# A change to a kernel

A Trainium2 kernel in raw Bass. Each change is traced through the code before it is run; then its result is given, and at the end why.

## The inputs

From the reference program:

~~~python
kernel_name = 'mk_recurrent_d2_jaxref_r8_9a9610'
~~~

The reference program's inputs, by name, type and shape:

~~~text
L0_attn_x: float32 [8, 512, 128]
L0_attn_W_dq: float32 [64, 128]
L0_attn_W_uq: float32 [128, 64]
L0_attn_W_dkv: float32 [64, 128]
L0_attn_W_uk: float32 [128, 64]
L0_attn_W_uv: float32 [128, 64]
L0_attn_W_o: float32 [128, 128]
L0_ffn_w1: float32 [8, 128, 64]
L0_ffn_b1: float32 [8, 64]
L0_ffn_w2: float32 [8, 64, 128]
L0_ffn_b2: float32 [8, 128]
L0_ffn_centroids: float32 [8, 128]
L0_ffn_w_route: float32 [8, 128]
L1_attn_Wk: float32 [64, 128]
L1_attn_bk: float32 [64]
L1_attn_Wv: float32 [128, 128]
L1_attn_bv: float32 [128]
L1_attn_Wq: float32 [64, 128]
L1_attn_bq: float32 [64]
L1_attn_gamma: float32 [128]
L1_attn_beta: float32 [128]
L1_ffn_weight: float32 [128, 128]
~~~

## The kernel

This version passes the check below. Parts that the changes do not touch are left out, as marked.

~~~python
from contextlib import ExitStack
import concourse.bass as bass
from concourse import mybir
ALU = mybir.AluOpType
ACT = mybir.ActivationFunctionType
F32 = mybir.dt.float32
BF16 = mybir.dt.bfloat16
AX_X = mybir.AxisListType.X
P = 128
HEADS, HD = 16, 8
EXPERTS, HID = 8, 64
DS = 64
VK = 128 + DS
LR = 0.01
LN_EPS = 1e-5
NORM_EPS = 1e-12
# ... lines 17 to 26 stand in the diff
UNITS = 10
ONES = 1 + 0x3F80 / 2 ** 23
LEVELS = 7
SQ = 32
IN_SQUARE = 4
A_PIECES = ("xnt", "q", "k", "logits", "gt", "m_rows0", "h0", "h1", "h2", "h3", "v", "gb0", "gb1", "gb2", "gb3", "m_rows1", "out")
C0_PIECES = ("c_xn2t", "c_kt", "c_vk", "c_gram", "lev_a1", "lev_a2", "lev_a3", "lev_a4", "lev_a5", "lev_a6",
             "lev_d1", "lev_d2", "lev_d3", "lev_d4", "lev_d5", "c_u0", "c_u1", "c_u2", "c_u3", "c_r1", "c_r2", "c_r3", "c_y0", "c_y1", "c_y2")
# ... lines 35 to 71 left out
PLAN_SECOND = ("load_x", "ln1_stats", "ln1_rstd", "ln1_norm", "xnt", "q", "k", "stacks0", "stacks1")
PLAN_NEXT = ("rn", "logits", "gates", "gate_norm", "gt", "h0", "h1", "h2", "h3", "gelu", "v", "m_parts0", "m_rows0", "m_parts1")
# ... lines 74 to 76 left out
class SecondLayer:
    TILES3, TILES2 = 10, 5
    def __init__(self, tiles3, tiles2, vk, squares, small, banks):
# ... lines 80 to 83 left out
        self.diag, self.inv_sq, self.invT_sq, self.a_sq = (squares4[:, n, :].rearrange("p (i c) -> p i c", c=SQ) for n in range(4))
# ... lines 85 to 91 left out
class Seq:
    def __init__(self, c):
        self.c, self.parity = c, c % 2
    def count(self, per, k):
        return self.c * per + k
def head_of(grp, hh):
    return FH * (grp // FILLS) + FILLS * hh + grp % FILLS
def iteration(second, nxt, cur, prev, older, plan=PLAN):
    for step in range(1 + max(at[0] for at in plan)):
        for u in range(UNITS):
            if step < GROUPS:
                yield "unit", (cur, nxt, step, u)
            for name in plan.get((step, u), []):
                if name.startswith("fill"):
                    yield "fill", (int(name.removeprefix("fill")),)
# ... lines 107 to 110 left out
                of = second if name in PLAN_SECOND else nxt if name in PLAN_NEXT else \
                    cur if name in PLAN_CURRENT or name.startswith("last:") else older if name in PLAN_OLDER else prev
                name = name.removeprefix("last:").removeprefix("prev:")
                if of is not None:
                    yield name, (of, step) if name in ("pv0", "pv1") else (of, step - 1) if name in ("pv2", "yt") else (of,)
# ... lines 116 to 125 left out
def numbers(pieces, last_apart=False):
    table, count = {}, [0, 0]
    for piece, at in schedule():
        if piece in pieces:
            own = int(last_apart and at[0].c == SEQUENCES - 1)
            table[at[0].c, piece] = count[own]
# ... lines 132 to 138 left out
def two_layers(nc, x_in, W_dq, W_uq, W_dkv, W_uk, W_uv, W_o, w1_in, b1_in, w2_in, b2_in, cent_in, route_in,
               Wk_in, bk_in, Wv_in, bv_in, Wq_in, bq_in, gamma_in, beta_in, sign_in, out):
    SEQS, TOK, D = x_in.shape
    NT = TOK // P
    QL = W_dq.shape[0]
    KVL = W_dkv.shape[0]
    NC = EXPERTS * HID // P
    assert D == P and NT == 4 and SEQS == SEQUENCES and NC == 4
    with ExitStack() as ctx:
        def sb(name, shape, dt=F32):
            return ctx.enter_context(nc.sbuf_tensor(name, shape, dt))
# ... lines 150 to 153 left out
        ps_s = psum("ps_s", [P, 2, 512])
        ps_e = psum("ps_e", [P, 2, 512])
# ... lines 156 to 160 left out
        identb = sb("identb", [P, P], BF16)
        negmask = sb("negmask", [P, P], BF16)
        eye_sq = sb("eye_sq", [P, SQ])
        low_sq = sb("low_sq", [P, SQ])
        up_sq = sb("up_sq", [P, IN_SQUARE, SQ])
        strict = sb("strict", [P, P])
        pick = sb("pick", [MAXROW, NC, P], BF16)
# ... lines 168 to 173 stand in the diff
        uqT = sb("uqT", [QL, P])
        oT = sb("oT", [P, P])
        wqeT = sb("wqeT", [P, P])
        keffT = sb("keffT", [KVL, P])
        veff = sb("veff", [KVL, P])
        w_q = sb("w_q", [P, P])
        w_k = sb("w_k", [P, P])
# ... lines 181 to 192 left out
        b2p = sb("b2p", [MAXROW, PARTS, P], BF16)
# ... lines 194 to 204 left out
        qst = [sb(f"qst{p}", [P, HEADS, TOK], BF16) for p in range(2)]
        kst = [sb(f"kst{p}", [P, HEADS, TOK], BF16) for p in range(2)]
        vaug = sb("vaug", [P, NT, HEADS, 32])
# ... lines 208 to 212 left out
        xnT = [sb(f"xnT{p}", [P, TOK]) for p in range(2)]
# ... lines 214 to 216 left out
        parts = [sb(n, [P, PARTS, TOK], BF16) for n in ("qparts", "kparts")]
        rest = [xn[:, :, :].rearrange("p i d -> p (i d)"), sb("krest", [P, TOK])[:, :]]
# ... lines 219 to 229 left out
        gparts = sb("gparts", [P, NT, PARTS, QUAD], BF16)
        gT = sb("gT", [MAXROW, TOK], BF16)
        hid = sb("hid", [P, NC, TOK])
        tG = sb("tG", [P, TOK])
        cand = sb("cand", [P, NT, HEADS, 3])
        nm = sb("nm", [P, NT, HALF_HEADS])
        nmrest = sb("nmrest", [P, NT, HALF_HEADS])
# ... lines 237 to 242 stand in the diff
        def tile3(t):
            return t.rearrange("p (i d) -> p i d", i=NT)
        small = (stats, mv, vare, rstd)
        body = SecondLayer([tile3(sb(f"second{n}", [P, TOK])[:, :]) for n in range(SecondLayer.TILES3)],
                           [sb(f"second_flat{n}", [P, TOK])[:, :] for n in range(SecondLayer.TILES2)],
                           sb("vk", [P, NT, VK])[:, :, :], [sb(n, [P, P])[:, :] for n in ("rhs", "u_sb", "state")], small,
                           (ps_c0[:, :], ps_c1[:, :]))
        done = [t[:, 2 * n:2 * n + 2, :].bitcast(F32) for t in (qst[0], kst[0]) for n in range(HEADS // 2)]
        small = [[None, sb(f"last_{n}", shape)] for n, shape in (
            ("stats", [P, NT, 6]), ("mv", [P, NT, 2]), ("vare", [P, 2, NT]), ("rstd", [P, 2, NT]))]
        last = SecondLayer([t.rearrange("p a (x d) -> p (a x) d", d=P) for t in done[:SecondLayer.TILES3]],
                           [t.rearrange("p a c -> p (a c)") for t in done[SecondLayer.TILES3:SecondLayer.TILES3 + SecondLayer.TILES2]],
                           parts[0][:, :, :].rearrange("p r q -> p (r q)").bitcast(F32).rearrange("p (i d) -> p i d", i=NT),
                           [rest[1][:, P * n:P * n + P] for n in range(3)], small, (ps_s[:, 0, :], ps_s[:, 1, :]))
# ... lines 257 to 263 stand in the diff
        s_filled s_emptied e_filled e_emptied
        stats0 stats1 mv0 mv1 var0 var1 rstd0 rstd1 norm0 norm1 norm2
        ss_ready ssm_ready rn_ready hi_ready mid_ready parts_ready
        cos_ready top_ready keep_ready dlt_ready ex_ready gm_ready gsum_ready grec_ready gate_ready
        ghi_ready grest_ready gmid_ready gparts_ready gelu_ready tg_ready
        nm_ready mhi_ready mrest_ready mmid_ready mparts_ready
        rden_ready attg_ready x1_ready y3_filled early_ready sy_ready
        diag_ready dtmp_ready inv1_ready invt_ready pair_ready blocks_ready turned_ready tf_ready syg_ready out_ready""".split()
        S = {n: sem(n) for n in names}
        second_names = """c0_filled c0_emptied c1_filled c1_emptied stats1 mv1 var1 rstd1 norm1 norm2
        diag_ready dtmp_ready inv1_ready invt_ready pair_ready blocks_ready turned_ready tf_ready syg_ready out_ready stored""".split()
        body.S = S
        last.S = {n: sem("last_" + n) for n in second_names}
# ... lines 277 to 283 left out
        def half_bank(bank, lv, a):
            return bank[:, :].rearrange("p (i n a w) -> p i n a w", i=NT, a=2, w=1 << lv)[:, :, :, a, :]
        def bcast(ap, axis, n):
            ap = ap.unsqueeze(axis)
            shape = list(ap.shape)
            shape[axis] = n
            return ap.to_broadcast(shape)
        def run(pieces):
            for name, at in schedule():
                if name in pieces:
                    pieces[name](*at)
# ... lines 295 to 303 left out
        late_loads = [
            (nat["o"][:, :], W_o), (nat["uv"][:, :], W_uv), (nat["wk"][:, :], Wk_in), (nat["wq"][:, :], Wq_in), (nat["wv"][:, :], Wv_in),
            (nat["sg"][:, :], sign_in)]
        zero_loads = [(b2f[QUAD * r + EXPERTS * n:QUAD * r + EXPERTS * (n + 1), :], b2_in) for r in range(PARTS) for n in range(PARTS)] + [
            (vecs[0:NC, :], b1_in.rearrange("(c a) f -> c (a f)", a=2)), (vecs[NC:NC + 1, :], row(gamma_in)),
            (vecs[NC + 1:NC + 2, :], row(beta_in)), (vecs[NC + 2:NC + 3, DS:P], row(bk_in)), (vecs[NC + 3:NC + 4, DS:P], row(bq_in)),
            (vkrow[:, 0:P], row(bv_in)), (vkrow[:, P:P + DS], row(bk_in))]
        Q_LOADED, K_LOADED, LATE_LOADED = 16 * len(q_loads), 16 * len(k_loads), 16 * len(late_loads)
# ... lines 312 to 323 stand in the diff
            def dram(view, b):
                return view[b.c]
            def load_residual(b):
                after(sp, S["x1_ready"], b.count(1, 0))
                sp.dma_start(x_res[:, :, :], dram(x_view, b)).then_inc(S["res_loaded"], 16)
            def load_x(b):
                sp.wait_ge(S["parts_ready"], b.count(2, -1))
                sp.dma_start(xn[:, :, :], dram(x_view, b)).then_inc(S["x_loaded"], 16)
            def write_parts(b, n):
                after(sp, S[f"stack_loaded1_{b.parity}"], 16 * STACK_DMAS * (b.c // 2))
                for r, ready in enumerate(("hi_ready", "mid_ready", "parts_ready")):
                    sp.wait_ge(S[ready], b.count(2, n + 1))
                    to = (q_scratch[b.parity][:, r], k_scratch[b.parity][r])[n]
                    sp.dma_start(to.rearrange("d h q -> h d q"), parts[n][:, r, :]).then_inc(S["scratch_written"], 16)
            def load_stacks(b, half):
                heads = slice(HALF_HEADS * half, HALF_HEADS * (half + 1))
                span = slice(HALF_HEADS * TOK * half, HALF_HEADS * TOK * (half + 1))
# ... lines 341 to 352 stand in the diff
                after(sp, S["mrow_loaded"], b.count(32, 16 * half))
                sp.dma_start(max_scratch, mrow[:, :]).then_inc(S["mscratch_written"], 16)
                sp.wait_ge(S["mscratch_written"], b.count(32, 16 * half + 16))
                sp.dma_start(qst[b.parity][PAIRS:SROWS, HALF_HEADS * half:HALF_HEADS * (half + 1), :].rearrange("r h q -> r (h q)"),
                             max_scratch.rearrange("(r h) q -> r h q", r=PARTS)[:, 0:HALF_HEADS, :].rearrange("r h q -> r (h q)"),
                             max_dma_last_dim=4096).then_inc(S["mrow_loaded"], 16)
# ... lines 359 to 367 stand in the diff
                    return store_last(b, slice(NT - 1, NT), 2)
                sp.wait_ge(r.S["out_ready"], o.count(1, 1))
                sp.dma_start(dram(out_view, b), r.out_sb[:, :, :]).then_inc(r.S["stored"], 16)
            def store_last(b, tiles, n):
                sp.wait_ge(last.S["out_ready"], n)
                sp.dma_start(dram(out_view, b)[:, tiles, :], last.out_sb[:, tiles, :]).then_inc(last.S["stored"], 16)
            run({"gb0": load_residual, "load_x": load_x, "q": lambda b: write_parts(b, 0), "k": lambda b: write_parts(b, 1),
                     "stacks0": lambda b: load_stacks(b, 0), "stacks1": lambda b: load_stacks(b, 1),
                     "m_rows0": lambda b: m_rows(b, 0), "m_rows1": lambda b: m_rows(b, 1), "late_loads": load_late, "c_out": c_out,
                     "early_out": lambda b: store_last(b, slice(0, NT - 1), 1)})
            sp.wait_ge(body.S["stored"], 16 * (SEQS - 1))
            sp.wait_ge(last.S["stored"], 32)
        @block.gpsimd
        def _(pool):
            g = nc.gpsimd
            steps = [0]
            def chain(ins):
                steps[0] += 1
                ins.then_inc(S["mask_step"], 1)
                pool.wait_ge(S["mask_step"], steps[0])
            chain(g.memset(b2f[:, :], 0.0))
            chain(g.memset(vecs[:, :], 0.0))
            chain(g.memset(vkrow[:, :], 0.0))
            g.memset(halfpow[:, :, :], -0.5).then_inc(S["small_zeroed"], 1)
            chain(g.memset(ident[:, :], 0.0))
            chain(g.affine_select(out=ident[:, :], in_=ident[:, :], compare_op=ALU.not_equal, fill=1.0, base=0,
                                  pattern=[[-1, P]], channel_multiplier=1))
            chain(g.tensor_copy(identb[:, :], ident[:, :]))
# ... lines 396 to 405 stand in the diff
                chain(g.memset(cand[:, :, :, :], -3e38))
                chain(g.memset(mparts[:, :, :, :], 0.0))
                chain(g.memset(gparts[:, :, :, :], 0.0))
                g.memset(gT[:, :], 0.0).then_inc(S["const_ready"], 1)
            def centroids():
                pool.wait_ge(S["cent_ss_ready"], 1)
                chain(g.tensor_scalar(cent_rn[:, 0:1], cent_ss[:, :], NORM_EPS * NORM_EPS, None, ALU.max))
                g.tensor_tensor(cent_rn[:, 1:2], cent_rn[:, 0:1], halfpow[0:EXPERTS, 0, 0:1], ALU.pow).then_inc(S["cent_rn_ready"], 1)
            def masks():
                chain(g.memset(vaug[:, :, :, :], 0.0))
                for odd in range(FILLS):
                    chain(g.memset(vaug[:, :, odd:HEADS:FILLS, FW * odd + HD:FW * odd + HD + 1], 1.0))
                chain(g.memset(pick[:, :, :], 0.0))
                for r in range(PARTS):
                    chain(g.affine_select(out=pick[:, :, :].rearrange("p c (a f) -> p c a f", a=2),
                                          in_=pick[:, :, :].rearrange("p c (a f) -> p c a f", a=2),
                                          compare_op=ALU.not_equal, fill=1.0, base=-EXPERTS * r,
                                          pattern=[[-2, NC], [-1, 2], [0, HID]], channel_multiplier=1))
                pool.sem_inc(S["masks_ready"], 1)
            def masks2():
                chain(g.memset(strict[:, :], 1.0))
                chain(g.affine_select(out=strict[:, :], in_=strict[:, :], compare_op=ALU.is_gt, fill=0.0, base=0,
                                      pattern=[[1, P]], channel_multiplier=-1))
                full = body.hn
                low = full[:, 0, :].rearrange("p (n a) -> p n a", a=2)[:, :, 0]
                chain(g.memset(full[:, :, :], 0.0))
                chain(g.memset(low, 1.0))
                chain(g.affine_select(out=low, in_=low, compare_op=ALU.is_equal, fill=0.0, base=-1,
                                      pattern=[[-2, P // 2]], channel_multiplier=1))
                for n in range(P // SQ):
                    sq = slice(SQ * n, SQ * n + SQ)
                    chain(g.tensor_copy(low_sq[sq, :], full[sq, 0, sq]))
                    chain(g.tensor_copy(eye_sq[sq, :], ident[sq, sq]))
                chain(g.memset(full[:, :, :], 0.0))
                for lv in range(1, IN_SQUARE + 1):
# ... lines 441 to 443 left out
                    chain(g.memset(second, 1.0))
                    chain(g.affine_select(out=second, in_=second, compare_op=ALU.is_ge, fill=0.0, base=0,
                                          pattern=[[-2 * w, nb], [0, w]], channel_multiplier=1))
                    chain(g.affine_select(out=second, in_=second, compare_op=ALU.is_ge, fill=0.0, base=w - 1,
                                          pattern=[[2 * w, nb], [0, w]], channel_multiplier=-1))
                for n in range(P // SQ):
                    sq = slice(SQ * n, SQ * n + SQ)
                    chain(g.tensor_copy(up_sq[sq, :, :], full[sq, :, sq]))
                chain(g.memset(body.invT, 0.0))
                chain(g.memset(body.inv_lo, 0.0))
# ... lines 454 to 480 left out
            def gates(b):
                pool.wait_ge(S["gate_ready"], b.count(1, 1))
                def rows(n):
                    return gparts[:, :, :, EXPERTS * n:EXPERTS * (n + 1)]
                g.tensor_copy(rows(0), bcast(gate[:, :, :], 2, PARTS)).then_inc(S["ghi_ready"], 1)
# ... lines 486 to 488 left out
                g.tensor_copy(rows(1), bcast(grest[:, :, :], 2, PARTS)).then_inc(S["gmid_ready"], 1)
                pool.wait_ge(S["gmid_ready"], b.count(1, 1))
                g.tensor_tensor(rows(2), bcast(grest[:, :, :], 2, PARTS), rows(1), ALU.subtract).then_inc(S["gparts_ready"], 1)
            def m_parts(b, half):
                H = HALF_HEADS
# ... lines 494 to 505 left out
            def x1_piece(b):
                p = b.parity
# ... lines 508 to 515 left out
            def c_gram(b):
                r, o = second_layer(b)
                pool.wait_ge(r.S["diag_ready"], o.count(P // SQ, P // SQ))
                g.tensor_tensor(r.a_sq, r.diag, bcast(low_sq[:, :], 1, NT), ALU.mult).then_inc(r.S["dtmp_ready"], 1)
                pool.wait_ge(r.S["dtmp_ready"], o.count(1, 1))
                g.tensor_tensor(r.inv_sq, bcast(eye_sq[:, :], 1, NT), r.a_sq, ALU.subtract).then_inc(r.S["inv1_ready"], 1)
                g.tensor_tensor(r.pair_up[:, 0, :, :], r.diag, bcast(up_sq[:, 0, :], 1, NT), ALU.mult).then_inc(r.S["pair_ready"], 1)
                more = IN_SQUARE - 1
                g.tensor_tensor(r.pair_up[:, 1:, :, :], bcast(r.diag, 1, more), bcast(up_sq[:, 1:, :], 2, NT), ALU.mult)\
                    .then_inc(r.S["pair_ready"], 1)
            def c_out(b):
# ... lines 527 to 536 left out
                g.tensor_tensor(r.out_sb[:, :, :], x1[b.parity][:, :, :], r.syg[:, :, :], ALU.add).then_inc(r.S["out_ready"], 1)
            def c_ffn(b):
# ... lines 539 to 545 left out
                g.tensor_tensor(last.out_sb[:, :, :], x1[b.parity][:, :, :], last.syg[:, :, :], ALU.add).then_inc(S["early_ready"], 1)
# ... lines 547 to 557 left out
        def _(pe):
            mm, tr = nc.tensor.matmul, nc.tensor.transpose
            pe.wait_ge(S["const_ready"], 1)
            done = [0]
            def prep(ins):
                done[0] += 1
                ins.then_inc(S["prep_pe"], 1)
            def ready(n):
                pe.wait_ge(S["prep_out"], n)
            def before_maxima():
                pe.wait_ge(S["const_ready"], 4)
                keep_busy(4)
            def keep_busy(n):
                for _ in range(n):
                    mm(ps_e[:, 1, :].rearrange("p (a c) -> p a c", c=P), identb[:, :], bcast(identb[:, :], 1, 4), start=True, stop=True,
                       skip_group_check=True)
            def weights():
                keep_busy(4)
                pe.wait_ge(S["q_loaded"], Q_LOADED)
                prep(tr(ps_s[0:QL, 0, 0:P], nat["uq"][:, :], ident[:, :]))
                keep_busy(1)
                ready(1)
                prep(mm(ps_s[:, 1, 0:P], uqT[:, :], nat["dq"][:, :], start=True, stop=True))
                prep(mm(ps_e[:, 0, 0:P], nat["dq"][:, :], uqT[:, :], start=True, stop=True))
# ... lines 582 to 584 left out
                prep(mm(ps_c0[0:KVL, 0:P], nat["uk"][:, :], wqeT[:, :], start=True, stop=True))
                keep_busy(1)
            def weight_k():
                ready(4)
                prep(mm(ps_c1[:, 0:P], nat["dkv"][:, :], keffT[:, :], start=True, stop=True))
            def prepare():
                pe.wait_ge(S["loaded"], LOADED)
# ... lines 592 to 598 left out
            def prepare2():
# ... lines 600 to 603 left out
                prep(tr(ps_c1[:, P:2 * P], nat["sg"][:, :], ident[:, :]))
                prep(tr(ps_v[:, 0:P], nat["wv"][:, :], ident[:, :]))
                prep(mm(ps_e[:, 0, 0:VK], ones_row[:, :], vkrow[:, :], start=True, stop=True))
            def prepare3():
                ready(14)
                prep(mm(ps_c0[0:KVL, 0:P], nat["uv"][:, :], oT[:, :], start=True, stop=True))
            def prepare4():
                ready(17)
# ... lines 612 to 618 stand in the diff
            def c0_fill(b, n):
                r, o = second_layer(b)
                after(pe, r.S["c0_emptied"], C0_NUMBER[b.c, n])
            def c1_fill(b, n):
                r, o = second_layer(b)
                after(pe, r.S["c1_emptied"], C1_NUMBER[b.c, n])
            def tok(i):
                return slice(i * P, (i + 1) * P)
            def xnt(b):
                a_fill(b, "xnt")
                pe.wait_ge(S["norm0"], b.count(NT, NT))
                for i in range(NT):
                    last = tr(ps_a[:, tok(i)], x_tile(b)[:, i, :], ident[:, :])
# ... lines 632 to 634 left out
            def qk(b, n):
                bank = ps_a
                if b.c == 0 and n == 1:
                    bank = ps_v
# ... lines 639 to 641 left out
                mm(bank[:, :], (w_q, w_k)[n][:, :], xnT[b.parity][:, :], start=True, stop=True).then_inc(S["a_filled"], 1)
                if b.c + n in (1, 2) and b.c < 2:
                    keep_busy(4)
            def v(b):
# ... lines 646 to 648 left out
                for i in range(NT):
                    last = mm(ps_a[:, tok(i)], xnT[b.parity][:, tok(i)], w_v[:, :], start=True, stop=True)
                last.then_inc(S["a_filled"], 1)
            def logits(b):
                a_fill(b, "logits")
                for i in range(NT):
                    last = mm(ps_a[:, 16 * i:16 * i + 16], xnT[b.parity][:, tok(i)], rwT[:, :], start=True, stop=True)
                last.then_inc(S["a_filled"], 1)
            def gt(b):
                a_fill(b, "gt")
                pe.wait_ge(S["gparts_ready"], b.count(1, 1))
                for i in range(NT):
                    last = tr(ps_a[:, :].bitcast(BF16)[0:MAXROW, tok(i)],
                              gparts[:, i, :, :].rearrange("p r e -> p (r e)"), identb[:, :])
                last.then_inc(S["a_filled"], 1)
            def h(b, c):
                a_fill(b, f"h{c}")
                mm(ps_a[:, :], w1s[:, 2 * c:2 * c + 2, :].rearrange("p e f -> p (e f)"), xnT[b.parity][:, :], start=True, stop=True)\
# ... lines 667 to 669 left out
            def gb(b, c):
                a_fill(b, f"gb{c}")
                mm(ps_a[:, :], pick[:, c, :], gT[:, :], start=True, stop=True).then_inc(S["a_filled"], 1)
            def out_piece(b):
                a_fill(b, "out")
                pe.wait_ge(S["b2_ready"], PARTS)
                for i in range(NT):
                    for c in range(NC):
                        mm(ps_a[:, tok(i)], hid[:, c, tok(i)], w2s[:, c, :], start=(i == 0 and c == 0), stop=False,
                           skip_group_check=True)
                    last = mm(ps_a[:, tok(i)], gT[:, tok(i)], b2s[:, :], start=False, stop=True, skip_group_check=True)
                last.then_inc(S["a_filled"], 1)
            def m_rows(b, half):
                a_fill(b, f"m_rows{half}")
                pe.wait_ge(S["mparts_ready"], b.count(2, half + 1))
                for i in range(NT):
                    last = tr(ps_a[:, :].bitcast(BF16)[0:PARTS * 32, tok(i)],
                              mparts[:, i, :, :].rearrange("p r h -> p (r h)"), identb[:, :])
                last.then_inc(S["a_filled"], 1)
            def unit(cur, nxt, grp, u):
                if nxt is not None:
                    s_unit(nxt, grp, u)
                if cur is not None:
                    e_unit(cur, grp, u)
                else:
                    keep_busy(1)
            def e_unit(b, grp, u):
                q, k = qst[b.parity], kst[b.parity]
                bank = u % 2
                after(pe, S["e_emptied"], b.count(GROUPS * UNITS, UNITS * grp + u - 1))
                if grp % 2 == 0 and u == 0:
                    pe.wait_ge(S["mrow_loaded"], b.count(32, 8 * grp + 16))
# ... lines 702 to 716 stand in the diff
                bank = u % 2
                after(pe, S["s_emptied"], b.count(GROUPS * UNITS, UNITS * grp + u - 1))
# ... lines 719 to 731 stand in the diff
                if piece == 0:
                    after(pe, S["v_emptied"], b.count(2 * FILLS, 2 * (grp // FILLS)))
                    if grp == 0:
                        pe.wait_ge(S["v_ready"], b.count(1, 1))
                        pe.wait_ge(S["a_emptied"], A_NUMBER[b.c, "v"] + 1)
                pe.wait_ge(S["e_emptied"], b.count(GROUPS * UNITS, UNITS * grp + (4, 8, 10)[piece]))
                for j, u0, at in (((0, 0, 0),), ((1, 4, 0), (3, 4, 384)), ((2, 8, 0),))[piece]:
                    for hh in range(GH):
                        u, o = (u0 + hh, at) if j != 2 else (u0 + hh // 2, 256 * (hh % 2))
                        last = mm(ps_v[32 * hh:32 * hh + 32, P * j:TOK], vaug[:, j, head_of(grp, hh), :],
                                  prob[:, u, o:o + TOK - P * j], start=(j == 0 and grp % FILLS == 0),
                                  stop=(j == 2 and grp % FILLS == FILLS - 1), skip_group_check=True)
                last.then_inc(S["pv_used"], 1)
            def yt(b, grp):
                if grp % FILLS < FILLS - 1:
                    return
                pe.wait_ge(S["v_emptied"], b.count(2 * FILLS, 2 * (grp // FILLS) + 1))
                for i in range(NT):
                    last = tr(ps_v[:, tok(i)], yT[:, tok(i)], ident[:, :])
                last.then_inc(S["yt_filled"], 1)
            def c_xn2t(b):
# ... lines 753 to 755 left out
                for i in range(NT):
                    last = tr(r.ps_c0[:, tok(i)], r.xn2[:, i, :], ident[:, :])
                last.then_inc(r.S["c0_filled"], 1)
            def c_ht(b):
# ... lines 760 to 762 left out
                for i in range(NT):
                    last = tr(r.ps_c1[:, tok(i)], r.hn[:, i, :], ident[:, :])
                last.then_inc(r.S["c1_filled"], 1)
            def c_kt(b):
# ... lines 767 to 769 left out
                mm(r.ps_c0[:, :], wkT[:, :], r.hT[:, :], start=True, stop=True).then_inc(r.S["c0_filled"], 1)
            def c_qt(b):
                r, o = second_layer(b)
                c1_fill(b, "c_qt")
                mm(r.ps_c1[:, :], wqT[:, :], r.hT[:, :], start=True, stop=True).then_inc(r.S["c1_filled"], 1)
            def c_vk(b):
                r, o = second_layer(b)
                for bank, fill, filled, n in ((r.ps_c0, c0_fill, "c0_filled", "c_vk"), (r.ps_c1, c1_fill, "c1_filled", "c_vk")):
                    fill(b, n)
                    for m in range(2):
                        i = m if bank is r.ps_c0 else 2 + m
                        last = mm(bank[:, VK * m:VK * (m + 1)], r.hT[:, tok(i)], wvk[:, :], start=True, stop=True)
                    last.then_inc(r.S[filled], 1)
            def c_gram(b):
                r, o = second_layer(b)
                c0_fill(b, "c_gram")
                for i in range(NT):
                    last = mm(r.ps_c0[:, tok(i)], r.kT[:, tok(i)], r.kT[:, tok(i)], start=True, stop=True)
                last.then_inc(r.S["c0_filled"], 1)
                c1_fill(b, "c_gram")
                for i in range(NT):
                    last = mm(r.ps_c1[:, tok(i)], r.kT[:, tok(i)], r.qT[:, tok(i)], start=True, stop=True)
                last.then_inc(r.S["c1_filled"], 1)
            def squares(bank, lhsT, rhs, at):
                for i in range(NT):
                    for row, col in at:
                        last = mm(bank[SQ * col:SQ * col + SQ, SQ * i:SQ * i + SQ], lhsT(row, col, i), rhs[SQ * row:SQ * row + SQ, i, :],
                                  start=True, stop=True, skip_group_check=True)
# ... lines 798 to 801 left out
            H = 2 * SQ
            def lev_a(b, lv):
# ... lines 804 to 813 left out
                else:
                    pe.wait_ge(r.S["blocks_ready"], blocks_moved(b))
                    pe.wait_ge(r.S["turned_ready"], o.count(P // SQ, P // SQ))
                    for i in range(NT):
                        last = mm(r.ps_c0[H:P, H * i:H * i + H], r.gram[0:H, i, H:P], r.inv_lo[0:H, i, :], start=True, stop=True,
                                  skip_group_check=True)
# ... lines 820 to 823 left out
            def lev_d(b, lv):
# ... lines 825 to 837 left out
                else:
                    for i in range(NT):
                        last = mm(r.ps_c1[0:H, H * i:H * i + H], r.a_hi[H:P, i, :], r.invT[H:P, i, H:P], start=True, stop=True,
                                  skip_group_check=True)
                    last.then_inc(r.S["c1_filled"], 1)
            def c_ffn(b):
# ... lines 844 to 846 left out
                for i in range(NT):
                    last = mm(r.ps_c1[:, tok(i)], r.xn2T[:, tok(i)], sgT[:, :], start=True, stop=True)
                last.then_inc(r.S["c1_filled"], 1)
            def y_tile(b, c):
# ... lines 851 to 853 left out
                return r.ps_c1[:, tok(c)], c == 0
            def c_r(b, c):
                r, o = second_layer(b)
                c0_fill(b, f"c_r{c}")
                mm(r.ps_c0[:, 0:P], r.kT[:, tok(c)], r.state[:, :], start=True, stop=True).then_inc(r.S["c0_filled"], 1)
                y, fresh = y_tile(b, c)
                mm(y, r.qT[:, tok(c)], r.state[:, :], start=fresh, stop=False, skip_group_check=True)
            def c_u(b, c):
# ... lines 862 to 866 left out
                mm(r.ps_c0[:, 0:P], r.invT[:, c, :], r.vk[:, 0, 0:P] if c == 0 else r.rhs[:, :], start=True, stop=True)\
                    .then_inc(r.S["c0_filled"], 1)
            def c_y(b, c):
# ... lines 870 to 873 left out
                if c < NT - 1:
                    mm(r.ps_c0[:, 0:P], r.vk[:, c, VK - P:VK], r.u_sb[:, :], start=True, stop=True).then_inc(r.S["c0_filled"], 1)
                y, fresh = y_tile(b, c)
                last = mm(y, r.kq[:, c, :], r.u_sb[:, :], start=(c == 0), stop=True, skip_group_check=True)
# ... lines 878 to 881 left out
            pieces = {"xnt": xnt, "q": lambda b: qk(b, 0), "k": lambda b: qk(b, 1), "v": v, "logits": logits, "gt": gt,
                      "out": out_piece, "m_rows0": lambda b: m_rows(b, 0), "m_rows1": lambda b: m_rows(b, 1), "pv0": lambda b, grp: pv(b, grp, 0), "pv1": lambda b, grp: pv(b, grp, 1), "pv2": lambda b, grp: pv(b, grp, 2), "yt": yt, "c_xn2t": c_xn2t, "c_ht": c_ht, "c_kt": c_kt,
# ... lines 884 to 894 left out
            run(pieces | {"unit": unit, "weights": weights, "prepare": prepare, "prepare2": prepare2, "prepare3": prepare3, "prepare4": prepare4,
                          "settle": settle, "weight_k": weight_k, "busy": before_maxima, "fill": keep_busy})
        @block.scalar
        def _(act):
# ... lines 899 to 903 left out
            def prep(n, dst, src, scale=None):
                act.wait_ge(S["prep_pe"], n)
                (copy(dst, src) if scale is None else nc.scalar.mul(dst, src, scale)).then_inc(S["prep_out"], 1)
            def weights():
                act.wait_ge(S["cent_loaded"], 16)
                af(cent_sq[:, :], nat["cent"][:, :], ACT.Square, accum_out=cent_ss[:, :]).then_inc(S["cent_ss_ready"], 1)
                prep(1, uqT[:, :], ps_s[0:QL, 0, 0:P])
                prep(2, wqeT[:, :], ps_s[:, 1, 0:P])
                prep(3, w_q[:, :], ps_e[:, 0, 0:P], 1.0 / sqrt_hd)
# ... lines 913 to 916 left out
            def prepare():
                act.wait_ge(S["loaded"], LOADED)
                act.wait_ge(S["route_loaded"], 16)
                act.wait_ge(S["cent_rn_ready"], 1)
                nc.scalar.mul(rw[0:EXPERTS, :], nat["cent"][:, :], cent_rn[:, 1:2]).then_inc(S["prep_out"], 1)
                prep(6, vecT[:, :], ps_c0[:, 0:NC + 4])
                act.wait_ge(S["prep_out"], 7)
                nc.scalar.mul(bq_lr[:, :], vecT[:, NC + 3:NC + 4], LR).then_inc(S["prep_out"], 1)
                prep(7, rwT[:, :], ps_c1[:, 0:2 * EXPERTS])
            def prepare2():
                act.wait_ge(S["const_ready"], 4)
# ... lines 928 to 931 left out
                af(sgT[:, :], ps_c1[:, P:2 * P], ACT.Sign).then_inc(S["prep_sign"], 1)
                act.wait_ge(S["prep_sign"], 1)
                nc.scalar.mul(sgT[:, :], sgT[:, :], 0.5).then_inc(S["prep_out"], 1)
                prep(12, wvk[:, 0:P], ps_v[:, 0:P])
                prep(13, vkbias[:, :], ps_e[:, 0, 0:VK])
# ... lines 937 to 948 left out
            def xnt(b):
                a_full(b, "xnt")
                copy(xnT[b.parity][:, :], ps_a[:, :]).then_inc(S["a_emptied"], 1)
# ... lines 952 to 957 left out
            def split_hi(b, n):
                a_full(b, ("q", "k")[n])
                after(act, S["scratch_written"], 16 * b.count(WRITE_DMAS, 0))
# ... lines 961 to 965 left out
            def v(b):
# ... lines 967 to 971 left out
                copy(vaug[:, :, 0:HEADS:FILLS, 0:HD], by_turn[:, :, :, 0, :]).then_inc(S["v_ready"], 1)
                copy(vaug[:, :, 1:HEADS:FILLS, FW:FW + HD], by_turn[:, :, :, 1, :]).then_inc(S["a_emptied"], 1)
# ... lines 974 to 976 left out
            def gt(b):
                a_full(b, "gt")
                copy(gT[:, :], ps_a[:, :].bitcast(BF16)[0:MAXROW, 0:TOK]).then_inc(S["a_emptied"], 1)
# ... lines 980 to 989 left out
            def m_rows(b, half):
                a_full(b, f"m_rows{half}")
                after(act, S["mscratch_written"], b.count(32, 16 * half))
                copy(mrow[:, :], ps_a[:, :].bitcast(BF16)[0:PARTS * 32, 0:TOK]).then_inc(S["a_emptied"], 1)
            def unit(cur, nxt, grp, u):
                if cur is None:
                    return
                act.wait_ge(S["e_filled"], cur.count(GROUPS * UNITS, UNITS * grp + u + 1))
                if u in (0, 4, 8):
                    after(act, S["pv_used"], cur.count(3 * GROUPS, 3 * (grp - 1) + u // 4 + 1))
                af(prob[:, u, :], ps_e[:, u % 2, :], ACT.Exp).then_inc(S["e_emptied"], 1)
            def pv(b, grp):
                if grp != FILLS - 1:
                    return
                act.wait_ge(S["pv_used"], b.count(3 * GROUPS, 3 * grp + 3))
# ... lines 1005 to 1021 left out
            def c_gram(b):
                r, o = second_layer(b)
                c0_full(b, "c_gram")
                for n in range(P // SQ):
                    sq = slice(SQ * n, SQ * n + SQ)
                    nc.scalar.mul(r.diag[sq, :, :], r.ps_c0[sq, :].rearrange("p (i d) -> p i d", i=NT)[:, :, sq], LR).then_inc(r.S["diag_ready"], 1)
# ... lines 1028 to 1063 left out
        def _(dve):
            vec = nc.vector
            def prepare():
                dve.wait_ge(S["loaded"], LOADED)
                vec.tensor_scalar(w2s[:, :, :], w2s[:, :, :], 0.5, None, ALU.mult).then_inc(S["prep_out2"], 1)
                vec.tensor_scalar(b2r[:, 0, :], b2f[:, :], 0.5, None, ALU.mult).then_inc(S["prep_out2"], 1)
                dve.wait_ge(S["prep_out2"], 2)
                vec.tensor_copy(b2p[:, 0, :], b2r[:, 0, :]).then_inc(S["prep_out2"], 1)
                dve.wait_ge(S["prep_out2"], 3)
                vec.tensor_tensor(b2r[:, 1, :], b2r[:, 0, :], b2p[:, 0, :], ALU.subtract).then_inc(S["prep_out2"], 1)
                dve.wait_ge(S["prep_out2"], 4)
                vec.tensor_copy(b2p[:, 1, :], b2r[:, 1, :]).then_inc(S["prep_out2"], 1)
                dve.wait_ge(S["prep_out2"], 5)
                vec.tensor_tensor(b2p[:, 2, :], b2r[:, 1, :], b2p[:, 1, :], ALU.subtract).then_inc(S["prep_out2"], 1)
                dve.wait_ge(S["prep_out2"], 6)
                for r in range(PARTS):
                    vec.tensor_copy(b2s[QUAD * r:QUAD * (r + 1), :], b2p[QUAD * r:QUAD * (r + 1), r, :]).then_inc(S["b2_ready"], 1)
            def before_maxima():
                dve.wait_ge(S["const_ready"], 4)
            def settle():
                dve.wait_ge(S["masks_ready"], 2)
                dve.wait_ge(S["prep_out"], PREP_OUT)
# ... lines 1086 to 1093 left out
            def ln_stats(n, b):
# ... lines 1095 to 1098 left out
                else:
                    dve.wait_ge(S["x1_ready"], b.count(1, 1))
                    src = x1[b.parity]
# ... lines 1102 to 1106 left out
            def ln_norm(n, b):
                r, o = second_layer(b) if n else (body, b)
                src, dst = ((x_tile(b), x_tile(b)), (x1[b.parity], r.xn2), (x1[b.parity], r.hn))[n]
# ... lines 1110 to 1118 left out
            def split_rest(b, n):
                dve.wait_ge(S["hi_ready"], b.count(2, n + 1))
                after(dve, S["parts_ready"], b.count(2, 0))
                bank = ps_v if b.c == 0 and n == 1 else ps_a
                vec.tensor_tensor(rest[n], bank[:, :], parts[n][:, 0, :], ALU.subtract).then_inc(S["a_emptied"], 1)
# ... lines 1124 to 1128 left out
            def logits(b):
# ... lines 1130 to 1132 left out
                vec.tensor_tensor(coss[:, :, :], lg[:, :, 0:EXPERTS], bcast(rn[:, :], 2, EXPERTS), ALU.mult).then_inc(S["cos_ready"], 1)
# ... lines 1134 to 1138 left out
            def gates(b):
# ... lines 1140 to 1142 left out
                vec.tensor_tensor(keep[:, :, :], logit[:, :, :], top8[:, :, 1:2].to_broadcast([P, NT, EXPERTS]), ALU.is_ge)\
                    .then_inc(S["keep_ready"], 1)
            def gate_norm(b):
# ... lines 1146 to 1153 left out
                vec.tensor_tensor(gate[:, :, :], gm[:, :, :], bcast(grec[:, :], 2, EXPERTS), ALU.mult).then_inc(S["gate_ready"], 1)
# ... lines 1155 to 1163 left out
            def unit(cur, nxt, mgrp, u):
                if nxt is None:
                    return
                i, keys, hds = S_UNIT[u]
# ... lines 1168 to 1171 left out
                vec.tensor_reduce(cand[:, i, h0:h0 + FILLS * (len(hds) - 1) + 1:FILLS, S_SLOT[u]],
                                  ps_s[:, u % 2, :].rearrange("p (a c) -> p a c", a=len(hds)), AX_X, ALU.max)\
                    .then_inc(S["s_emptied"], 1)
            def m_parts(b, half):
                dve.wait_ge(S["s_emptied"], b.count(GROUPS * UNITS, GROUPS * UNITS * (half + 1) // 2))
                after(dve, S["mparts_ready"], b.count(2, half))
                vec.tensor_reduce(nm[:, :, :], cand[:, :, HALF_HEADS * half:HALF_HEADS * (half + 1), :], AX_X, ALU.max, negate=True)\
                    .then_inc(S["nm_ready"], 1)
            def pv(b, grp):
                if grp == GROUPS - 1:
                    dve.wait_ge(S["pv_used"], b.count(3 * GROUPS, 3 * grp + 3))
                    vec.tensor_copy(yT[:, :], ps_v[:, :]).then_inc(S["v_emptied"], 1)
            def yt(b, grp):
                fill = grp // FILLS
                if grp % FILLS < FILLS - 1:
                    return
                dve.wait_ge(S["yt_filled"], b.count(FILLS, fill + 1))
                y = ps_v[:, :].rearrange("p (i h e) -> p i h e", i=NT, h=FH)
                if fill == 0:
                    after(dve, S["x1_ready"], b.count(1, 0))
                after(dve, S["v_emptied"], b.count(2 * FILLS, 2 * fill))
                vec.reciprocal(rden[:, :, :], y[:, :, :, HD]).then_inc(S["rden_ready"], 1)
                dve.wait_ge(S["rden_ready"], b.count(FILLS, fill + 1))
                w = FH * HD
                vec.tensor_tensor(att[:, :, w * fill:w * (fill + 1)].rearrange("p i (h d) -> p i h d", h=FH), y[:, :, :, 0:HD],
                                  bcast(rden[:, :, :], 3, HD), ALU.mult).then_inc(S["v_emptied"], 1)
            def c_vk(b):
                r, o = second_layer(b)
                bias = bcast(vkbias[:, :], 1, 2)
# ... lines 1201 to 1204 left out
            def c_gram(b):
                r, o = second_layer(b)
                c1_full(b, "c_gram")
                vec.tensor_tensor(r.kq[:, :, :], r.ps_c1[:, :].rearrange("p (i d) -> p i d", i=NT), bcast(strict[:, :], 1, NT), ALU.mult)\
# ... lines 1209 to 1216 left out
            def lev_d(b, lv):
                r, o = second_layer(b)
                H = P // 2
                def bank(t, rows, width):
                    return t[rows, 0:NT * width].rearrange("p (i c) -> p i c", c=width)
                if lv <= IN_SQUARE:
                    c0_full(b, f"lev_d{lv}")
                    vec.tensor_tensor(r.inv_sq, r.inv_sq, bank(r.ps_c0, slice(0, P), SQ), ALU.subtract).then_inc(r.S["c0_emptied"], 1)
                    dve.wait_ge(r.S["c0_emptied"], C0_NUMBER[b.c, f"lev_d{lv}"] + 1)
                    squares_turned(r)
                elif lv == IN_SQUARE + 1:
                    c0_full(b, f"lev_d{lv}")
                    rows = slice(SQ, 2 * SQ)
                    vec.tensor_scalar(r.inv_lo[rows, :, 0:SQ], bank(r.ps_c0, rows, SQ), -1.0, None, ALU.mult).then_inc(r.S["c0_emptied"], 1)
                    c1_full(b, f"lev_d{lv}")
                    rows = slice(0, SQ)
                    vec.tensor_scalar(r.invT[rows, :, SQ:2 * SQ], bank(r.ps_c1, rows, SQ), -1.0, None, ALU.mult).then_inc(r.S["invt_ready"], 1)
                    rows = slice(H, H + SQ)
                    vec.tensor_scalar(r.invT[rows, :, H + SQ:P], bank(r.ps_c1, rows, SQ), -1.0, None, ALU.mult).then_inc(r.S["c1_emptied"], 1)
                else:
                    c1_full(b, f"lev_d{lv}")
                    vec.tensor_scalar(r.invT[0:H, :, H:P], bank(r.ps_c1, slice(0, H), H), -1.0, None, ALU.mult).then_inc(r.S["c1_emptied"], 1)
# ... lines 1239 to 1254 left out
            def x1_piece(b):
# ... lines 1256 to 1262 left out
                vec.tensor_tensor(x1[b.parity][:, :, :], x_res[:, :, :], att[:, :, :], ALU.add).then_inc(S["x1_ready"], 1)
            def add_output(tiles, bank, filled, n):
                n_tiles = tiles.stop - tiles.start
                dve.wait_ge(S["early_ready"], 1)
                y = bank.rearrange("p (i d) -> p i d", d=P)
# ... lines 1268 to 1303 left out
S_UNIT = [(i, (P * i, P * i + P), (0, 1, 2, 3)) for i in range(4)] + [
# ... lines 1305 to 1328 left out
~~~

## The check

Each version is built for the chip and then run in the instruction-level simulator with its race detector on. The run must end, and the outputs must be finite and agree with the reference within bounds. A version can fail by a data race, a semaphore race, a deadlock, NaN or inf, wrong values, a read of memory that it has not written, or a refusal by the build. The simulator fills memory that was never written with NaN and refuses most reads of bytes that still belong to an earlier tile.

## Change 1, to the kernel above

~~~diff
--- before.py
+++ after.py
@@ -17,10 +17,12 @@
 NEG = -1e30
 PARTS = 3
 QUAD = 32
-STACK_DMAS, WRITE_DMAS = 4, 6
+STACK_DMAS, WRITE_DMAS = 5, 6
 PAIRS = PARTS * PARTS * HD
 MAXROW = 96
 SROWS = PAIRS + PARTS
+MROWS = 128 - SROWS
+EVEN = 48
 HALF_HEADS = 8
 GROUPS, GH = 4, 4
 FILLS, FH, FW = 2, 8, 16
@@ -168,6 +170,7 @@
         halfpow = sb("halfpow", [P, 2, 4])
         ones_row = sb("ones_row", [1, P])
         ones_bf = sb("ones_bf", [PARTS, TOK], BF16)
+        zeros_bf = sb("zeros_bf", [PARTS, TOK], BF16)
         nat = {n: sb("nat_" + n, s) for n, s in (
             ("dq", [QL, P]), ("uq", [P, QL]), ("dkv", [KVL, P]), ("uk", [P, KVL]), ("uv", [P, KVL]), ("o", [P, P]),
             ("wk", [DS, P]), ("wv", [P, P]), ("wq", [DS, P]), ("sg", [P, P]), ("cent", [EXPERTS, P]))}
@@ -237,6 +240,7 @@
         mparts = sb("mparts", [P, NT, PARTS, 32], BF16)
         mrow = sb("mrow", [PARTS * 32, TOK], BF16)
         prob = sb("prob", [P, UNITS, 512])
+        q_pad, k_pad = (prob[0:MROWS, 0, 256 * n:256 * n + 256].bitcast(BF16) for n in range(2))
         yT = sb("yT", [P, TOK])
         rden = sb("rden", [P, NT, FH])
         att = sb("att", [P, NT, P])
@@ -257,7 +261,7 @@
         max_scratch = nc.dram_tensor("max_scratch", (PARTS * 32, TOK), BF16).ap()
         q_scratch = nc.dram_tensor("q_scratch", (2, HD, PARTS, HEADS, TOK), BF16).ap()
         k_scratch = nc.dram_tensor("k_scratch", (2, PARTS, HD, HEADS, TOK), BF16).ap()
-        names = """const_ready mask_step loaded ones_ready ones_loaded prep_pe prep_out prep_out2 prep_sign small_zeroed b2_ready
+        names = """pad_ready pads_loaded0 pads_loaded1 zeros_ready const_ready mask_step loaded ones_ready prep_pe prep_out prep_out2 prep_sign small_zeroed b2_ready
         q_loaded k_loaded cent_loaded route_loaded second_loaded late_loaded cent_ss_ready cent_rn_ready masks_ready
         x_loaded res_loaded scratch_written stack_loaded0_0 stack_loaded1_0 stack_loaded0_1 stack_loaded1_1 mscratch_written mrow_loaded stored
         a_filled a_emptied c0_filled c0_emptied c1_filled c1_emptied pv_used yt_filled v_emptied v_ready
@@ -312,12 +316,21 @@
         LOADED = 16 * (len(loads) + len(zero_loads))
         @block.sync
         def _(sp):
+            def load_pads(p):
+                few = MROWS - EVEN
+                sp.wait_ge(S["pad_ready"], 2)
+                for st, pad in ((qst[p], q_pad), (kst[p], k_pad)):
+                    sp.dma_start(st[SROWS + few:P, :, :], bcast(pad[few:MROWS, :], 1, HEADS)).then_inc(S[f"pads_loaded{p}"], 16)
+                    sp.dma_start(st[SROWS:SROWS + few, :, :], bcast(pad[0:few, :], 1, HEADS)).then_inc(S[f"pads_loaded{p}"], 16)
+                sp.wait_ge(S["ones_ready"], 1)
+                sp.dma_start(kst[p][PAIRS:SROWS, :, :], bcast(ones_bf[:, :], 1, HEADS)).then_inc(S[f"pads_loaded{p}"], 16)
             sp.dma_start(xn[:, :, :], x_view[0]).then_inc(S["x_loaded"], 16)
             for dst, src in q_loads:
                 sp.dma_start(dst, src).then_inc(S["q_loaded"], 16)
             for dst, src in k_loads:
                 sp.dma_start(dst, src).then_inc(S["k_loaded"], 16)
             sp.dma_start(att[:, :, :], x_view[1]).then_inc(S["second_loaded"], 16)
+            load_pads(0)
             sp.wait_ge(S["small_zeroed"], 1)
             for dst, src in zero_loads + loads:
                 sp.dma_start(dst, src).then_inc(S["loaded"], 16)
@@ -341,12 +354,14 @@
                 loaded = S[f"stack_loaded{half}_{b.parity}"]
                 after(sp, S["e_filled"], b.count(GROUPS * UNITS, GROUPS * UNITS * (half - 3) // 2))
                 sp.wait_ge(S["scratch_written"], 16 * b.count(WRITE_DMAS, WRITE_DMAS))
+                sp.wait_ge(S["zeros_ready"], 1)
                 q_rows = q_scratch[b.parity].rearrange("d r h q -> (d r) (h q)")[:, span]
                 k_rows = k_scratch[b.parity].rearrange("s d h q -> (s d) (h q)")[:, span]
                 n3 = PARTS * HD
                 for s in range(PARTS):
                     sp.dma_start(qst[b.parity][n3 * s:n3 * s + n3, heads, :].rearrange("p h q -> p (h q)"), q_rows,
                                  max_dma_last_dim=4096).then_inc(loaded, 16)
+                sp.dma_start(qst[b.parity][PAIRS:SROWS, heads, :], bcast(zeros_bf[:, :], 1, HALF_HEADS)).then_inc(loaded, 16)
                 sp.dma_start(kst[b.parity][0:PAIRS, heads, :].rearrange("p h q -> p (h q)"), bcast(k_rows, 1, PARTS)).then_inc(loaded, 16)
             def m_rows(b, half):
                 sp.wait_ge(S["a_emptied"], A_NUMBER[b.c, f"m_rows{half}"] + 1)
@@ -359,9 +374,7 @@
             def load_late():
                 for dst, src in late_loads:
                     sp.dma_start(dst, src).then_inc(S["late_loaded"], 16)
-                sp.wait_ge(S["ones_ready"], 1)
-                for p in range(2):
-                    sp.dma_start(kst[p][PAIRS:SROWS, :, :], bcast(ones_bf[:, :], 1, HEADS)).then_inc(S["ones_loaded"], 16)
+                load_pads(1)
             def c_out(b):
                 r, o = second_layer(b)
                 if b.c == SEQS - 1:
@@ -396,10 +409,13 @@
             g.memset(body.state, 0.0).then_inc(S["const_ready"], 1)
             chain(g.memset(ones_row[:, :], 1.0))
             g.memset(ones_bf[:, :], 1.0).then_inc(S["ones_ready"], 1)
+            g.memset(zeros_bf[:, :], 0.0).then_inc(S["zeros_ready"], 1)
+            chain(g.memset(negmask[:, :], 0.0))
+            chain(g.affine_select(out=negmask[:, :], in_=negmask[:, :], compare_op=ALU.is_ge, fill=NEG, base=0,
+                                  pattern=[[-1, P]], channel_multiplier=1))
+            for pad, of in ((q_pad, identb), (k_pad, negmask)):
+                g.tensor_copy(pad.rearrange("p (i c) -> p i c", c=P), bcast(of[0:MROWS, :], 1, NT)).then_inc(S["pad_ready"], 1)
             def constants():
-                chain(g.memset(negmask[:, :], 0.0))
-                chain(g.affine_select(out=negmask[:, :], in_=negmask[:, :], compare_op=ALU.is_ge, fill=NEG, base=0,
-                                      pattern=[[-1, P]], channel_multiplier=1))
                 for n, t in enumerate((wkT[:, 0:DS], wqT[:, 0:DS])):
                     g.memset(t, 0.0).then_inc(S["const_ready"], 1)
                     pool.wait_ge(S["const_ready"], n + 2)
@@ -612,7 +628,6 @@
                 prep(mm(ps_c1[:, 0:P], nat["dkv"][:, :], veff[:, :], start=True, stop=True))
             def settle():
                 pe.wait_ge(S["masks_ready"], 2)
-                pe.wait_ge(S["ones_loaded"], 32)
                 ready(PREP_OUT)
             def a_fill(b, n):
                 after(pe, S["a_emptied"], A_NUMBER[b.c, n])
@@ -702,15 +717,18 @@
                 todo = [(u, 0, 0)] if u < 4 else [(u - 4, 1, 0), (u - 4, 3, 384)] if u < 8 else \
                     [(2 * (u - 8), 2, 0), (2 * (u - 8) + 1, 2, 256)]
                 if u < 4:
-                    diag = ps_e[:, bank, 0:P].rearrange("p (a c) -> p a c", a=1)
+                    diag = ps_e[:, bank, MROWS:P].rearrange("p (a c) -> p a c", a=1)
                 else:
                     step = 384 if u < 8 else 256
-                    diag = ps_e[:, bank, :].rearrange("p (a c) -> p a c", c=P)[:, 0:step // P + 1:step // P, :]
-                mm(diag, negmask[:, :], bcast(identb[:, :], 1, len(todo)), start=True, stop=False, skip_group_check=True)
+                    diag = ps_e[:, bank, :].rearrange("p (a c) -> p a c", c=P)[:, 0:step // P + 1:step // P, MROWS:P]
+                mm(diag, negmask[:, :], bcast(identb[:, MROWS:P], 1, len(todo)), start=True, stop=False, skip_group_check=True)
                 for hh, j, at in todo:
                     hd = head_of(grp, hh)
-                    last = mm(ps_e[:, bank, at:at + TOK - P * j], k[0:SROWS, hd, tok(j)], q[0:SROWS, hd, P * j:TOK],
+                    last = mm(ps_e[:, bank, at:at + P], k[:, hd, tok(j)], q[:, hd, tok(j)],
                               start=False, stop=True, skip_group_check=True)
+                    if j < NT - 1:
+                        last = mm(ps_e[:, bank, at + P:at + TOK - P * j], k[0:SROWS, hd, tok(j)], q[0:SROWS, hd, P * (j + 1):TOK],
+                                  start=False, stop=True, skip_group_check=True)
                 last.then_inc(S["e_filled"], 1)
             def s_unit(b, grp, u):
                 q, k = qst[b.parity], kst[b.parity]
@@ -719,13 +737,17 @@
                 if grp % 2 == 0 and u == 0:
                     pe.wait_ge(S[f"stack_loaded{grp // 2}_{b.parity}"], 16 * STACK_DMAS * (b.c // 2 + 1))
                 i, keys, hds = S_UNIT[u]
+                if b.c < 2 and grp == 0 and u == 0:
+                    pe.wait_ge(S[f"pads_loaded{b.parity}"], 80)
+                rows = P if u < NT else PAIRS
                 for n, hh in enumerate(hds):
                     w = keys[1] - keys[0]
                     hd = head_of(grp, hh)
-                    last = mm(ps_s[:, bank, w * n:w * (n + 1)], q[0:PAIRS, hd, tok(i)], k[0:PAIRS, hd, keys[0]:keys[1]],
+                    last = mm(ps_s[:, bank, w * n:w * (n + 1)], q[0:rows, hd, tok(i)], k[0:rows, hd, keys[0]:keys[1]],
                               start=(n == 0), stop=True, skip_group_check=True)
                 if u < NT:
-                    last = mm(ps_s[:, bank, :].rearrange("p (a c) -> p a c", a=GH), identb[:, :], bcast(negmask[:, :], 1, GH),
+                    last = mm(ps_s[:, bank, :].rearrange("p (a c) -> p a c", a=GH)[:, :, MROWS:P], identb[:, :],
+                              bcast(negmask[:, MROWS:P], 1, GH),
                               start=False, stop=True, skip_group_check=True)
                 last.then_inc(S["s_filled"], 1)
             def pv(b, grp, piece):
~~~

### Trace

1. Hunks in order.
 - Constants: STACK_DMAS 4 to 5, MROWS = 128 - 75 = 53, EVEN = 48.
 - New `zeros_bf` [3, 512] bf16, 1 KiB a partition.
 - `q_pad`, `k_pad` are bf16 views of `prob[0:53, 0, :]`.
 - Semaphores `pad_ready`, `pads_loaded0/1`, `zeros_ready` come in; `ones_loaded` goes.
 - sync: `load_pads(p)`, called with 0 early and with 1 in `load_late`; a zeros DMA in `load_stacks`.
 - gpsimd: zeros, `negmask` moved earlier, two pad copies.
 - PE: the `ones_loaded` wait leaves `settle`; `e_unit` and `s_unit` take mask rows from the stacks.

2. Pad shapes. `prob[0:53, 0, 0:256]` is 256 fp32, so 512 bf16; `pad.rearrange("p (i c) -> p i c", c=P)` is [53, 4, 128], matching `bcast(of[0:MROWS, :], 1, NT)`. The two pads take bytes 0..1023 and 1024..2047, so they are disjoint. With `few` = 5, `st[80:128]` takes `pad[5:53]` (48 rows) and `st[75:80]` takes `pad[0:5]`. Row 75 + r holds pad row r in both stacks. Each DMA is [n, 16, 512] bf16 to bf16, with the repeat only in the source, which the Trainium skill's DMA page allows.

3. Are the pad sources written in time? `identb` and `negmask` are both finished through `chain`, which increments `mask_step` and waits. The copies follow and bring `pad_ready` to 2 from one engine; sync waits for 2. The ones rows wait on `ones_ready`, and the zeros DMA on `zeros_ready`. Every source is covered.

4. Could the early `load_pads(0)` deadlock? Sync stops on `pad_ready` before `zero_loads`. Before that increment gpsimd does only memsets, selects and copies whose waits are on its own `mask_step`. Nothing there needs a later sync DMA. `load_pads(1)` meets counts already reached.

5. Counts. `load_pads` issues 2 × 2 + 1 = 5 DMAs, 80 in all; `s_unit` waits 80 at `b.c < 2 and grp == 0 and u == 0`. `load_stacks` issues 3 + 1 + 1 = 5 per half, as STACK_DMAS says; PE waits 80 × (c//2 + 1), so 80 for c = 0 and 1, 160 for c = 2. `write_parts` uses the same constant. All are full totals, and c+2's DMAs come only after `e_filled` of c, so no partial sum meets a wait.

6. The `prob` scratch: can ACT's first Exp overwrite slot 0 while `load_pads(1)` still reads it? In `unit(cur=0, nxt=1, 0, 0)`, `s_unit(nxt, ...)` is called before `e_unit(cur, ...)`. So PE waits `pads_loaded1` ≥ 80, then issues E unit 0 of sequence 0, whose `e_filled` ACT awaits before writing `prob[:, 0, :]`. The earlier passes with `cur` None write no `prob`. Ordered by that chain.

7. The removed `ones_loaded` wait: the ones rows now count into `pads_loaded`, which PE awaits in the first `s_unit` of each parity; `e_unit` of the same sequence follows on PE. No printed line still names `ones_loaded`.

8. Rows 72:75 of `qst` are now read in S with `rows = P`. What do they hold? Zeros, from the fourth stack DMA, against ones in `kst`, so the term is 0. Would the maxima of the same sequence land too soon? `m_rows` half 0 goes through `a_emptied`, `mparts_ready` and DVE's wait for `s_emptied` of 20 units. Groups 0 and 1 have heads 0..7 by `head_of`, exactly that half. For half 1 it is 40 units.

9. And the reverse, the zeros of c+2 over the maxima of c? For c+2, half 0 waits 40(c+2) - 60 = 40c + 20 E units; half 1 waits 40(c+2) - 40 = 40c + 40. These cover all E readers of the half's heads, and PE itself waited on `mrow_loaded` before them, so the write-after-write is ordered as well. Partitions 75:128 are not touched by these DMAs, so the pads persist.

10. Mask algebra in S. `negmask[p, c]` is NEG for c > p. Pads add, for query m < 53, `negmask[m, key]` over all keys. The trailing matmul adds `negmask[m, n]` for keys n ≥ 53. Query 10, key 20: pads alone. Query 10, key 60: both, -2e30, finite. Query 60, key 70: matmul alone. Query 60, key 20: neither, rightly. Units u ≥ 4 read 72 rows and need no mask.

11. Mask algebra in E. Output rows are keys, columns queries. The opening matmul covers queries 53..127 with rhs `identb[:, 53:128]`; pads cover queries 0..52. Together each diagonal block is masked once. The maxima rows times ones still enter. Off-diagonal matmuls read 75 rows, so no pads leak there.

12. Columns. u = 0: diagonal 0:128, rest 128:512 against q 128:512. u = 4: j = 1 at 0:128 and 128:384 (q 256:512); j = 3 at 384:512, no rest. u = 8: 0:128, 128:256, 256:384, 384:512. The strided start outputs are [128, 1 or 2, 75], equal to the rhs.

13. Does the narrower `start=True` leave stale sums in columns 0:53? The Trainium skill's PSUM page says the first matmul clears the bits of the whole 2 KiB bank in the written quadrants. All four quadrants are written, so columns 0:53 and the off-diagonal columns have clear bits and are overwritten, while 53:128 accumulate. In S the n = 0 matmul starts the bank and the mask matmul comes last, adding onto set bits.

14. NaN from the pads? They are ident zeros and ones against 0 or -1e30, all written; every product is finite.

15. The `last` layer reuses `qst[0]` and `kst[0]`; its first write and guard are left out. PE now reads 128 rows rather than 75 there, but in the same instructions and heads, so a guard on E completion covers both. Any other early uses of `prob` would also be unprinted.

16. Operand rules: 53 × 2 = 106 bytes is aligned for bf16 under the SBUF page's element rule; gpsimd writes only SBUF; three more semaphores net is modest, and SBUF growth is 1 KiB.

17. Weighing: no fault follows from the printed lines. The riskiest access is ACT's first `prob[:, 0, :]` write against `load_pads(1)`, closed by `pe.wait_ge(S[f"pads_loaded{b.parity}"], 80)` ahead of `e_unit`. The forecast is that the version passes, with leftover doubt in any unprinted users of `prob` and stack rows 75..127.

Verdict before the run: it passes the check (chance of passing: 84 in 100).

### Result

The version passed the check. It also gave the right result on a Trainium2 chip.

## Why change 1 passed

A near version failed with a data race:

~~~text
RaceCondition: Single-core race (core 0)
READ(kst0) without proper synchronization with prior op WRITE(kst0) that updates ones_loaded to 16, but this READ only waited on ones_loaded >= 0. The prior op is SDMA packets on HWDGE queue of SP (qSPDynamicHW) engines 0,1,2 (#54 on engine 0).
Prior Instruction I-120 :  SP DMACopy wait:S[ones_ready]>=1 out=[dt.bfloat16@kst0_set+589824:[[8192, 3], [512, 16], [1, 512]]] in=[dt.bfloat16@ones_bf_set:[[512, 3], [0, 16], [1, 512]]] queue=qSPDynamicHW mode=Copy oob_is_err=True cce_op=AluOpType.bypass single_packet=False ant_dge_precooked=False  update:S[ones_loaded]+=16
[cut]
~~~

From that version to this one (the hunks that bear on the fault; 3 others are left out):

~~~diff
--- before.py
+++ after.py
@@ -630,5 +629,4 @@
             def settle():
                 pe.wait_ge(S["masks_ready"], 2)
-                pe.wait_ge(S["ones_loaded"], 32)
                 ready(PREP_OUT)
             def a_fill(b, n):
@@ -741,5 +739,5 @@
                 i, keys, hds = S_UNIT[u]
                 if b.c < 2 and grp == 0 and u == 0:
-                    pe.wait_ge(S[f"pads_loaded{b.parity}"], 64)
+                    pe.wait_ge(S[f"pads_loaded{b.parity}"], 80)
                 rows = P if u < NT else PAIRS
                 for n, hh in enumerate(hds):
~~~

The easiest place to break was the ones rows of `kst`. The change sets `rows = P if u < NT else PAIRS`, so the first score units now read all 128 partitions of `kst[p]`. That includes rows 72 to 74, which they skipped when they read `k[0:PAIRS, ...]`. By the message the near version still counted the ones on `ones_loaded`, most likely from `load_late` as in the starting kernel (those lines are not printed), while `s_unit` waited only for `pads_loaded` at 64, the four pad DMAs.

The message names the pair's write: `kst0_set+589824`, which is 72 × 8192, three partitions, from `ones_bf`. It says that the read "only waited on ones_loaded >= 0". The reader's instruction is cut; by the code it is likely a matmul of `s_unit` with `rows` = 128.

Here the ones DMA is the fifth in `load_pads`, on the same semaphore, and `pe.wait_ge(S[f"pads_loaded{b.parity}"], 80)` asks for all 5 × 16. The rule comes from the message and the Trainium skill's DMA page: a DMA's data has landed only at its full count, and queue order does not replace the wait.

In the starting kernel the ones DMA stood in `load_late`. Scores read only 72 rows there, and `settle` waited for `ones_loaded` at 32; its place before the first `e_unit` is not printed.

The trace in hindsight. The forecast was right. Step 7 decided it, with the counts of step 5 and the wider read noted in step 8: the ones rows now fall under the 80 that PE awaits before reading them. Recounted, 5 × 16 = 80, 53 pad rows, 75 mask columns and the 40c + 20 bound all hold. Step 17 ranked the `prob` overwrite as riskiest, while the near run broke on the ones rows; the same wait closes both. Step 4's "does only memsets, selects and copies" rests on printed lines, those of the kernel and of the diff; step 15 left the guard of the `last` layer and other early uses of `prob` open. The pass settles these in the simulator; the run on the chip gave the right result.

To carry over. When a matmul is widened to read more partitions of a stack, list every DMA that fills the added rows with what that read needs, and check that a wait ahead of the first widened read counts each one in full.
